# A change to a kernel

A Trainium2 kernel in Tile. Each change is traced through the code before it is run; then its result is given, and at the end why.

## The inputs

From the reference program:

~~~python
kernel_name = 'mk_prb_d2_jaxref_r4_730af6'
~~~

The reference program's inputs, by name, type and shape:

~~~text
L0_attn_x: float32 [1, 4096, 256]
L0_attn_W_q: float32 [256, 256]
L0_attn_W_k: float32 [256, 256]
L0_attn_W_v: float32 [256, 256]
L0_attn_W_g: float32 [256, 256]
L0_attn_W_o: float32 [256, 256]
L0_attn_log_decay: float32 [256]
L0_ffn_expert_sel: float32 [16, 256]
L0_ffn_keys: float32 [16, 256, 128]
L0_ffn_values: float32 [16, 128, 256]
L1_attn_Wg: float32 [4, 256, 256]
L1_attn_bg: float32 [4, 256]
L1_attn_Wv: float32 [4, 256, 256]
L1_attn_bv: float32 [4, 256]
L1_attn_Wd: float32 [4, 256, 256]
L1_attn_bd: float32 [4, 256]
L1_attn_gate_W: float32 [256, 4]
L1_ffn_gate_w: float32 [8, 256]
L1_ffn_gate_b: float32 [8]
L1_ffn_expert_bias: float32 [8]
L1_ffn_w1: float32 [8, 256, 1024]
L1_ffn_b1: float32 [8, 1024]
L1_ffn_w2: float32 [8, 1024, 256]
L1_ffn_b2: float32 [8, 256]
~~~

## The kernel

This version passes the check below.

~~~python
from contextlib import ExitStack
import numpy as np
import concourse.bass as bass
import concourse.tile as tile
from concourse import mybir
from concourse._compat import with_exitstack
from concourse.masks import make_identity, make_upper_triangular
F32 = mybir.dt.float32
I32 = mybir.dt.int32
AF = mybir.ActivationFunctionType
ALU = mybir.AluOpType
AX = mybir.AxisListType
P = 128
T, D = 4096, 256
DC = D // P
CHUNK = 32
TB = 512
NB = T // TB
NT = TB // P
NTT = T // P
E0, H0 = 16, 128
EG = 4
SG = 2
M = 4
E1, FF = 8, 1024
FC = FF // P
SL = 256
SN = SL // P
NS = (T + E1 * (SL - 1)) // SL
NG = M + E1
EPS = 1e-5
RG = T + SL
PADS = E1 * RG
PE = mybir.EngineType.PE
@with_exitstack
def tile_two_layers(
    ctx: ExitStack,
    tc: tile.TileContext,
    x: bass.AP,
    w_qkgvo: bass.AP,
    log_decay: bass.AP,
    e_sel: bass.AP,
    e_keys: bass.AP,
    e_vals: bass.AP,
    w_scan: bass.AP,
    b_scan: bass.AP,
    w_gate: bass.AP,
    gate_b: bass.AP,
    expert_bias: bass.AP,
    w1: bass.AP,
    b1: bass.AP,
    w2: bass.AP,
    b2: bass.AP,
    out: bass.AP,
):
    nc = tc.nc
    const = ctx.enter_context(tc.tile_pool(name="const", bufs=1))
    dram = ctx.enter_context(tc.tile_pool(name="dram", bufs=1, space=bass.MemoryType.DRAM))
    res = ctx.enter_context(tc.tile_pool(name="res", bufs=1))
    small = ctx.enter_context(tc.tile_pool(name="small", bufs=3))
    ident = const.tile([P, P], F32, name="ident")
    make_identity(nc, ident)
    before = const.tile([P, P], F32, name="before")
    make_upper_triangular(nc, before, val=1.0, diag=False)
    ones = const.tile([P, P], F32, name="ones")
    nc.gpsimd.memset(ones, 1.0)
    eps = const.tile([P, 1], F32, name="eps")
    nc.gpsimd.memset(eps, EPS)
    xs = {}
    def load_x(b):
        xs[b] = res.tile([P, NT, D], F32, name=f"x_{b}", tag="x", bufs=5)
        nc.sync.dma_start(out=xs[b], in_=x[b * TB : (b + 1) * TB, :].rearrange("(n p) d -> p n d", p=P))
    load_x(0)
    dec = const.tile([P, 1], F32, name="dec")
    nc.sync.dma_start(out=dec, in_=log_decay[0:1, 0:1].broadcast_to([P, 1]))
    nc.scalar.activation(dec, dec, AF.Sigmoid)
    step = const.tile([P, P], F32, name="step")
    nc.vector.tensor_scalar(step, ones, dec, None, ALU.mult)
    nc.vector.memset(step.rearrange("p (g c) -> p g c", c=CHUNK)[:, :, 0:1], 0.0)
    mask = const.tile([P, P], F32, name="mask")
    nc.vector.tensor_tensor_scan(mask, step, ident, 0.0, ALU.mult, ALU.add)
    last = res.tile([P, M, DC], F32, name="last")
    iota = const.tile([P, NS], I32, name="iota")
    nc.gpsimd.iota(iota, pattern=[[1, NS]], base=0, channel_multiplier=0)
    count = const.tile([P, NS], F32, name="count")
    nc.vector.tensor_copy(count, iota)
    rank = const.tile([P, E1], F32, name="rank")
    nc.vector.tensor_scalar(rank, count[:, :E1], -1.0, float(E1), ALU.mult, ALU.add)
    ids = const.tile([P, NTT], I32, name="ids")
    nc.gpsimd.iota(ids, pattern=[[P, NTT]], base=0, channel_multiplier=1)
    region = const.tile([P, E1], F32, name="region")
    nc.vector.tensor_scalar(region, count[:, :E1], float(RG), None, ALU.mult)
    run = const.tile([P, E1], F32, name="run")
    nc.vector.tensor_copy(run, region)
    keep = const.tile([P, E1, NT], F32, name="keep")
    nc.vector.memset(keep, 1.0)
    nc.vector.memset(keep[:, :, 0:1], 0.0)
    pad = const.tile([P, D + 1], F32, name="pad")
    nc.gpsimd.memset(pad, 0.0)
    nc.gpsimd.memset(pad[:, D : D + 1].bitcast(I32), T)
    sel_d = [dram.tile([E0, TB], F32, name=f"sel_d_{b}") for b in range(NB)]
    comb_d = [dram.tile([M, TB], F32, name=f"comb_d_{b}") for b in range(NB)]
    xs_d = dram.tile([PADS + SL, D + 1], F32, name="xs_d")
    base_d = dram.tile([T + 1, D], F32, name="base_d")
    def layernorm(xt, xn, mv, rstd):
        st = small.tile([P, NT, nc.vector.BN_STATS_DIM], F32, name="st")
        for n in range(NT):
            nc.vector.bn_stats(st[:, n, :], xt[:, n, :])
            nc.vector.bn_aggr(mv[:, n, :], st[:, n, :])
        sd = small.tile([P, NT], F32, name="sd")
        nc.scalar.activation(sd, mv[:, :, 1], AF.Sqrt, bias=eps)
        nc.vector.reciprocal(rstd, sd)
        for n in range(NT):
            nc.vector.tensor_scalar(
                xn[:, n, :D], xt[:, n, :], mv[:, n, 0:1], rstd[:, n : n + 1], ALU.subtract, ALU.mult
            )
    def transposed(ps, dst, src):
        for c in range(DC):
            pt = ps.tile([P, TB], F32, name="pt", tag="ps")
            for n in range(NT):
                nc.tensor.transpose(pt[:, n * P : (n + 1) * P], src[:, n, c * P : (c + 1) * P], ident)
            nc.scalar.copy(dst[:, c, :], pt)
            yield
    def first_max(wk, lg, nt, k, name):
        top = wk.tile([P, nt], F32, name=f"top_{name}")
        nc.vector.tensor_reduce(top, lg, AX.X, ALU.max)
        oh = wk.tile([P, nt, k], F32, name=f"oh_{name}")
        nc.vector.tensor_tensor(oh, lg, top.unsqueeze(2).broadcast_to([P, nt, k]), ALU.is_equal)
        nc.vector.tensor_tensor(oh, oh, rank[:, E1 - k :].unsqueeze(1).broadcast_to([P, nt, k]), ALU.mult)
        lead = wk.tile([P, nt], F32, name=f"lead_{name}")
        nc.vector.tensor_reduce(lead, oh, AX.X, ALU.max)
        nc.vector.tensor_tensor(oh, oh, lead.unsqueeze(2).broadcast_to([P, nt, k]), ALU.is_equal)
        return top, oh
    w_scan_sb = const.tile([P, 3, M, DC, D], F32, name="w_scan_sb")
    bs = const.tile([P, 3, M, DC], F32, name="bs")
    sk = ctx.enter_context(tc.tile_pool(name="scan", bufs=1))
    psc1 = ctx.enter_context(tc.tile_pool(name="ps_scan", bufs=3, space=bass.MemoryType.PSUM))
    xn1T = {}
    def scans(b):
        acc = sk.tile([P, DC, TB], F32, name=f"acc1_{b}", tag="acc1", bufs=2)
        sums[b] = acc
        for m in range(M):
            cb = sk.tile([P, TB], F32, name=f"cb_{b}_{m}", tag="cb", bufs=3)
            nc.sync.dma_start(out=cb, in_=comb_d[b][m : m + 1, :].broadcast_to([P, TB]))
            for ec in range(DC):
                pp = []
                for i in range(3):
                    p = psc1.tile([P, TB], F32, name=f"p{i}_{b}_{m}_{ec}", tag="sc")
                    for c in range(DC):
                        nc.tensor.matmul(
                            p, w_scan_sb[:, i, m, c, ec * P : (ec + 1) * P], xn1T[b][:, c, :],
                            start=(c == 0), stop=(c == DC - 1),
                        )
                    pp.append(p)
                acts = []
                for i, f in enumerate((AF.Sigmoid, AF.Tanh, AF.Sigmoid)):
                    t = sk.tile([P, TB], F32, name=f"act{i}_{b}_{m}_{ec}", tag=f"act{i}", bufs=2)
                    nc.scalar.activation(t, pp[i], f, bias=bs[:, i, m, ec : ec + 1])
                    acts.append(t)
                g, v, a = acts
                nc.vector.tensor_mul(v, g, v)
                nc.vector.tensor_scalar(a, a, 0.998, 0.001, ALU.mult, ALU.add)
                h = sk.tile([P, TB], F32, name=f"h_{b}_{m}_{ec}", tag="h", bufs=2)
                state = last[:, m, ec : ec + 1]
                nc.vector.tensor_tensor_scan(h, a, v, 0.0 if b == 0 else state, ALU.mult, ALU.add)
                if b + 1 < NB:
                    nc.gpsimd.tensor_copy(state, h[:, TB - 1 : TB])
                if m == 0:
                    nc.vector.tensor_mul(acc[:, ec, :], h, cb)
                else:
                    nc.vector.tensor_mul(h, h, cb)
                    nc.vector.tensor_add(acc[:, ec, :], acc[:, ec, :], h)
                yield
    sums = {}
    def scans_out(b):
        acc = sums.pop(b)
        for k in range(NT // 2):
            pt = psc1.tile([P, 2, D], F32, name=f"pt1_{b}_{k}", tag="sc")
            for i in range(2):
                for ec in range(DC):
                    n = 2 * k + i
                    nc.tensor.transpose(
                        pt[:, i, ec * P : (ec + 1) * P], acc[:, ec, n * P : (n + 1) * P], ident
                    )
            nc.vector.tensor_add(xs[b][:, 2 * k : 2 * k + 2, :], xs[b][:, 2 * k : 2 * k + 2, :], pt)
        nc.sync.dma_start(out=base_d[b * TB : (b + 1) * TB, :].rearrange("(n p) d -> p n d", p=P), in_=xs[b])
    def all_scans():
        for b in range(NB):
            yield from scans(b)
    UNITS = M * DC
    SCANS_AT = [(), (8, 10, 12, 14)] + [range(1, E0, 2)] * 5 + [(0, 1, 2, 3, 9, 11, 13, 15)]
    scan_steps = all_scans()
    steps_done = 0
    def scan_step(k=1):
        nonlocal steps_done
        for _ in range(k):
            if steps_done % UNITS == 2 and steps_done // UNITS - 1 in sums:
                scans_out(steps_done // UNITS - 1)
            next(scan_steps)
            steps_done += 1
    def rest_of(it):
        for _ in it:
            pass
    filled, written = [], []
    def apart(dma, others, reason):
        for other in others:
            tc.declare_no_dep(dma.ins, other.ins, reason=reason)
        others.append(dma)
    ctx.enter_context(tc.manual_schedule(engines={PE}))
    with ExitStack() as l0:
        wp = l0.enter_context(tc.tile_pool(name="w0", bufs=1))
        wk = l0.enter_context(tc.tile_pool(name="work0", bufs=1))
        ps = l0.enter_context(tc.tile_pool(name="ps0", bufs=3, space=bass.MemoryType.PSUM))
        pacc = l0.enter_context(tc.tile_pool(name="pacc", bufs=2, space=bass.MemoryType.PSUM))
        es = wp.tile([P, DC, E0], F32, name="es")
        nc.sync.dma_start(out=es, in_=e_sel)
        def load_w(i, pool, **kw):
            w = pool.tile([P, DC, D], F32, name=f"w5_{i}", **kw)
            nc.sync.dma_start(out=w, in_=w_qkgvo[i])
            return w
        wq, wkk = (load_w(i, wk, tag="selb", bufs=3) for i in (0, 1))
        wg, wv, wo = (load_w(i, wp) for i in (2, 3, 4))
        load_x(1)
        keys, vals = [], []
        for g in range(E0 // EG):
            k = wp.tile([P, EG, DC, H0], F32, name=f"keys_{g}")
            nc.sync.dma_start(out=k, in_=e_keys[:, g * EG : (g + 1) * EG])
            keys.append(k)
            v = wp.tile([P, EG, D], F32, name=f"vals_{g}")
            nc.sync.dma_start(out=v, in_=e_vals[:, g * EG : (g + 1) * EG])
            vals.append(v)
        gate_w_sb = const.tile([P, DC, NG], F32, name="gate_w_sb")
        nc.sync.dma_start(out=gate_w_sb, in_=w_gate)
        gbias = const.tile([P, 2, E1], F32, name="gbias")
        nc.sync.dma_start(out=gbias[:, 0, :], in_=gate_b.broadcast_to([P, E1]))
        nc.sync.dma_start(out=gbias[:, 1, :], in_=expert_bias.broadcast_to([P, E1]))
        def load_late():
            nc.gpsimd.dma_start(out=w_scan_sb, in_=w_scan)
            nc.gpsimd.dma_start(out=bs, in_=b_scan)
            for n in range(SN):
                nc.gpsimd.dma_start(out=xs_d[PADS + n * P : PADS + (n + 1) * P, :], in_=pad)
            nc.gpsimd.dma_start(out=base_d[T : T + 1, :], in_=pad[0:1, :D])
        wqk = wp.tile([P, DC, D], F32, name="wqk")
        def fold():
            raw = []
            for j, w in enumerate((wq, wkk)):
                r = wk.tile([P, DC, D], F32, name=f"raw_{j}", tag=("v", "og")[j])
                pt = ps.tile([P, DC, D], F32, name=f"ptw_{j}", tag="ps")
                for ec in range(DC):
                    for c in range(DC):
                        nc.tensor.transpose(
                            pt[:, ec, c * P : (c + 1) * P], w[:, c, ec * P : (ec + 1) * P], ident
                        )
                nc.vector.tensor_copy(r, pt)
                raw.append(r)
            pw = ps.tile([P, DC, D], F32, name="pw", tag="ps")
            for c in range(DC):
                for ec in range(DC):
                    nc.tensor.matmul(
                        pw[:, c, :], raw[0][:, ec, c * P : (c + 1) * P], raw[1][:, ec, :],
                        start=(ec == 0), stop=(ec == DC - 1),
                    )
            nc.vector.tensor_copy(wqk, pw)
        def norm0(b, out):
            xn = wk.tile([P, NT, D], F32, name=f"xn_{b}", tag="xn", bufs=2)
            mv = small.tile([P, NT, 2], F32, name="mv")
            rstd = small.tile([P, NT], F32, name="rstd")
            layernorm(xs[b], xn, mv, rstd)
            yield
            xnT = wk.tile([P, DC, TB], F32, name=f"xnT_{b}", tag="xnT", bufs=2)
            yield from transposed(ps, xnT, xn)
            for n in range(NT):
                nc.gpsimd.tensor_add(xs[b][:, n, :], xs[b][:, n, :], xn[:, n, :])
            psel = ps.tile([P, TB], F32, name=f"psel_{b}", tag="ps")
            for c in range(DC):
                nc.tensor.matmul(psel[:E0, :], es[:, c, :], xnT[:, c, :], start=(c == 0), stop=(c == DC - 1))
            sel = wk.tile([E0, TB], F32, name=f"sel_{b}", tag="sel", bufs=1)
            nc.scalar.activation(sel, psel[:E0, :], AF.Sigmoid)
            nc.sync.dma_start(out=sel_d[b], in_=sel)
            out[b] = xnT
            yield
        def attention0(b, xnT):
            proj = []
            for i, w in enumerate((wqk, wg)):
                t = wk.tile([P, DC, TB], F32, name=f"proj{i}_{b}", tag=f"proj{i}")
                for ec in range(DC):
                    pp = ps.tile([P, TB], F32, name=f"pp{i}_{b}_{ec}", tag="ps")
                    for c in range(DC):
                        nc.tensor.matmul(
                            pp, w[:, c, ec * P : (ec + 1) * P], xnT[:, c, :], start=(c == 0), stop=(c == DC - 1)
                        )
                    if i == 1:
                        nc.scalar.activation(t[:, ec, :], pp, AF.Sigmoid)
                    else:
                        nc.scalar.copy(t[:, ec, :], pp)
                proj.append(t)
            yT, gT = proj
            pst = ps.tile([P, NT, P], F32, name=f"pst_{b}", tag="ps")
            for n in range(NT):
                for c in range(DC):
                    nc.tensor.matmul(
                        pst[:, n, :], xnT[:, c, n * P : (n + 1) * P], yT[:, c, n * P : (n + 1) * P],
                        start=(c == 0), stop=(c == DC - 1),
                    )
            sT = wk.tile([P, NT, P], F32, name=f"sT_{b}", tag="sT")
            nc.vector.tensor_tensor(sT, pst, mask.unsqueeze(1).broadcast_to([P, NT, P]), ALU.mult)
            v = wk.tile([P, NT, D], F32, name=f"v_{b}", tag="v")
            for h in range(NT // 2):
                pv = ps.tile([P, 2, D], F32, name=f"pv_{b}_{h}", tag="ps")
                for k in range(2):
                    n = 2 * h + k
                    for c in range(DC):
                        nc.tensor.matmul(
                            pv[:, k, :], xnT[:, c, n * P : (n + 1) * P], wv[:, c, :],
                            start=(c == 0), stop=(c == DC - 1),
                        )
                nc.scalar.copy(v[:, 2 * h : 2 * h + 2, :], pv)
            yield
            og = wk.tile([P, DC, TB], F32, name=f"og_{b}", tag="og")
            for ec in range(DC):
                po = ps.tile([P, TB], F32, name=f"po_{b}_{ec}", tag="ps")
                for n in range(NT):
                    nc.tensor.matmul(
                        po[:, n * P : (n + 1) * P], v[:, n, ec * P : (ec + 1) * P], sT[:, n, :], start=True, stop=True
                    )
                nc.vector.tensor_tensor(og[:, ec, :], po, gT[:, ec, :], ALU.mult)
            yield og
        def experts0(b, xnT, og, beside):
            acc = [pacc.tile([P, 2, D], F32, name=f"acc_{b}_{h}", tag="acc") for h in range(NT // 2)]
            selb, rs = {}, {}
            def scores(e):
                g, j = divmod(e, EG)
                if e % SG == 0:
                    sb = wk.tile([P, SG, TB], F32, name=f"selb_{b}_{e}", tag="selb", bufs=3)
                    nc.sync.dma_start(out=sb, in_=sel_d[b][e : e + SG, :].partition_broadcast(P))
                    selb[e // SG] = sb
                psc = ps.tile([P, TB], F32, name=f"psc_{b}_{e}", tag="ps")
                for c in range(DC):
                    nc.tensor.matmul(psc, keys[g][:, j, c, :], xnT[:, c, :], start=(c == 0), stop=(c == DC - 1))
                rs[e] = wk.tile([P, TB], F32, name=f"rs_{b}_{e}", tag="rs", bufs=3)
                nc.vector.scalar_tensor_tensor(rs[e], psc, 0.0, selb[e // SG][:, e % SG, :], ALU.max, ALU.mult)
            def into(n, lhsT, rhs, first, stop):
                nc.tensor.matmul(
                    acc[n // 2][:, n % 2, :], lhsT, rhs, start=first and n % 2 == 0, stop=stop, skip_group_check=True
                )
            scores(0)
            for n in range(NT):
                for c in range(DC):
                    into(n, og[:, c, n * P : (n + 1) * P], wo[:, c, :], c == 0, False)
            scores(1)
            for e in range(E0):
                if e + 2 < E0:
                    scores(e + 2)
                g, j = divmod(e, EG)
                for n in range(NT):
                    into(n, rs[e][:, n * P : (n + 1) * P], vals[g][:, j, :], False, e == E0 - 1)
                for step in beside.get(e, ()):
                    step()
            for h in range(NT // 2):
                at = xs[b][:, 2 * h : 2 * h + 2, :]
                nc.vector.tensor_add(at, at, acc[h])
        def norm1(b):
            xn = wk.tile([P, NT, D + 1], F32, name=f"xn1_{b}", tag="xn1", bufs=2)
            mv = small.tile([P, NT, 2], F32, name="mv")
            rstd = small.tile([P, NT], F32, name="rstd")
            layernorm(xs[b], xn, mv, rstd)
            nc.gpsimd.tensor_copy(xn[:, :, D : D + 1].bitcast(I32), ids[:, b * NT : (b + 1) * NT].unsqueeze(2))
            yield
            xn1T[b] = res.tile([P, DC, TB], F32, name=f"xn1T_{b}", tag="xn1T", bufs=2)
            yield from transposed(ps, xn1T[b], xn)
            pl = ps.tile([P, NT, NG], F32, name=f"pl_{b}", tag="ps")
            for n in range(NT):
                for c in range(DC):
                    nc.tensor.matmul(
                        pl[:, n, :], xn1T[b][:, c, n * P : (n + 1) * P], gate_w_sb[:, c, :],
                        start=(c == 0), stop=(c == DC - 1),
                    )
            lg = small.tile([P, NT, NG], F32, name="lg")
            nc.vector.tensor_copy(lg, pl)
            for k in range(2):
                nc.vector.tensor_tensor(
                    lg[:, :, M:], lg[:, :, M:], gbias[:, k, :].unsqueeze(1).broadcast_to([P, NT, E1]), ALU.add
                )
            v1, oh1 = first_max(small, lg[:, :, :M], NT, M, "m1")
            rest = small.tile([P, NT, M], F32, name="rest")
            nc.vector.scalar_tensor_tensor(rest, oh1, -3.0e38, lg[:, :, :M], ALU.mult, ALU.add)
            v2, oh2 = first_max(small, rest, NT, M, "m2")
            ex = small.tile([P, NT], F32, name="ex")
            nc.vector.tensor_sub(ex, v2, v1)
            nc.scalar.activation(ex, ex, AF.Exp)
            den = small.tile([P, NT], F32, name="den")
            nc.vector.tensor_scalar(den, ex, 1.0, None, ALU.add)
            nc.vector.reciprocal(den, den)
            nc.vector.tensor_mul(ex, ex, den)
            comb = small.tile([P, M, NT], F32, name="comb")
            comb_v = comb.rearrange("p m n -> p n m")
            nc.vector.tensor_tensor(comb_v, oh1, den.unsqueeze(2).broadcast_to([P, NT, M]), ALU.mult)
            nc.vector.tensor_tensor(oh2, oh2, ex.unsqueeze(2).broadcast_to([P, NT, M]), ALU.mult)
            nc.vector.tensor_add(comb_v, comb_v, oh2)
            _, oh = first_max(small, lg[:, :, M:], NT, E1, "e")
            yield
            pct = ps.tile([P, P], F32, name=f"pct_{b}", tag="ps")
            nc.tensor.transpose(pct[: M * NT, :], comb.rearrange("p m n -> p (m n)"), ident)
            combT = small.tile([M * NT, P], F32, name="combT")
            nc.vector.tensor_copy(combT, pct[: M * NT, :])
            nc.sync.dma_start(out=comb_d[b].rearrange("m (n p) -> (m n) p", p=P), in_=combT)
            pr = ps.tile([P, 2, NT, E1], F32, name=f"pr_{b}", tag="ps")
            for k, w in enumerate((before, ones)):
                nc.tensor.matmul(
                    pr[:, k].rearrange("p n e -> p (n e)"), w, oh.rearrange("p n e -> p (n e)"), start=True, stop=True
                )
            tot = small.tile([P, E1, NT], F32, name="tot")
            nc.vector.tensor_copy(tot, pr[:, 1].rearrange("p n e -> p e n"))
            upto = small.tile([P, E1, NT], F32, name="upto")
            nc.vector.tensor_tensor_scan(
                upto.rearrange("p e n -> p (e n)"), keep.rearrange("p e n -> p (e n)"),
                tot.rearrange("p e n -> p (e n)"), 0.0, ALU.mult, ALU.add,
            )
            nc.vector.tensor_sub(tot, upto, tot)
            nc.vector.tensor_tensor(tot, tot, run.unsqueeze(2).broadcast_to([P, E1, NT]), ALU.add)
            row = small.tile([P, NT, E1], F32, name="row")
            nc.vector.tensor_tensor(row, pr[:, 0], tot.rearrange("p e n -> p n e"), ALU.add)
            nc.vector.tensor_mul(row, row, oh)
            pos = small.tile([P, NT], F32, name="pos")
            nc.vector.tensor_reduce(pos, row, AX.X, ALU.add)
            pos_i = small.tile([P, NT], I32, name="pos_i")
            nc.vector.tensor_copy(pos_i, pos)
            nc.vector.tensor_add(run, run, upto[:, :, NT - 1])
            for n in range(NT):
                to = nc.gpsimd.indirect_dma_start(
                    out=xs_d, out_offset=bass.IndirectOffsetOnAxis(ap=pos_i[:, n : n + 1], axis=0),
                    in_=xn[:, n, :], in_offset=None,
                )
                apart(to, filled, "tokens' rows differ")
            yield
        xnT = {}
        rest_of(norm0(0, xnT))
        fold()
        for b in range(NB):
            att = attention0(b, xnT[b])
            next(att)
            if b + 1 < NB:
                ahead = norm0(b + 1, xnT)
                next(ahead)
            if b > 0:
                back = norm1(b - 1)
                next(back)
            og = next(att)
            if b + 2 < NB:
                load_x(b + 2)
            if b == 1:
                load_late()
            beside = {e: [] for e in range(E0)}
            if b > 0:
                for e in (0, 1, 2, 7):
                    beside[e].append(lambda: next(back))
            if b + 1 < NB:
                for e in (3, 4, 5):
                    beside[e].append(lambda: next(ahead))
            for e in SCANS_AT[b]:
                beside[e].append(scan_step)
            experts0(b, xnT[b], og, beside)
        back = norm1(NB - 1)
        next(back)
        scan_step(2)
        next(back)
        next(back)
        next(back)
        scan_step(2)
        rest_of(back)
    wk = ctx.enter_context(tc.tile_pool(name="work1", bufs=1))
    ps = ctx.enter_context(tc.tile_pool(name="ps1", bufs=5, space=bass.MemoryType.PSUM))
    NC = T // SL
    cnt = wk.tile([P, E1], F32, name="cnt")
    nc.vector.tensor_sub(cnt, run, region)
    starts = wk.tile([P, NS], F32, name="starts")
    nc.vector.tensor_scalar(starts, count, float(SL), None, ALU.mult)
    above = wk.tile([P, E1, NC], F32, name="above")
    nc.vector.tensor_tensor(
        above, cnt.unsqueeze(2).broadcast_to([P, E1, NC]),
        starts[:, :NC].unsqueeze(1).broadcast_to([P, E1, NC]), ALU.is_gt,
    )
    slots = wk.tile([P, E1], F32, name="slots")
    nc.vector.tensor_reduce(slots, above, AX.X, ALU.add)
    ends = wk.tile([P, E1], F32, name="ends")
    nc.vector.tensor_tensor_scan(ends, ones[:, :E1], slots, 0.0, ALU.mult, ALU.add)
    past = wk.tile([P, NS, E1], F32, name="past")
    nc.vector.tensor_tensor(
        past, ends.unsqueeze(1).broadcast_to([P, NS, E1]), count.unsqueeze(2).broadcast_to([P, NS, E1]), ALU.is_le
    )
    owner = wk.tile([P, NS], F32, name="owner")
    nc.vector.tensor_reduce(owner, past, AX.X, ALU.add)
    nc.vector.tensor_scalar(owner, owner, float(E1 - 1), None, ALU.min)
    owner_i = wk.tile([P, NS], I32, name="owner_i")
    nc.vector.tensor_copy(owner_i, owner)
    lead = wk.tile([P, E1], F32, name="lead")
    nc.vector.tensor_sub(lead, slots, ends)
    nc.vector.tensor_scalar(lead, lead, float(SL), None, ALU.mult)
    nc.vector.tensor_add(lead, lead, region)
    more = wk.tile([P, E1 - 1], F32, name="more")
    nc.vector.tensor_sub(more, lead[:, 1:], lead[:, : E1 - 1])
    part = wk.tile([P, NS, E1 - 1], F32, name="part")
    nc.vector.tensor_tensor(
        part, past[:, :, : E1 - 1], more.unsqueeze(1).broadcast_to([P, NS, E1 - 1]), ALU.mult
    )
    at = wk.tile([P, NS], F32, name="at")
    nc.vector.tensor_reduce(at, part, AX.X, ALU.add)
    nc.vector.tensor_add(at, at, starts)
    none = wk.tile([P, NS], F32, name="none")
    nc.vector.tensor_scalar(none, at, -1.0, float(PADS), ALU.mult, ALU.add)
    nc.vector.tensor_mul(none, none, past[:, :, E1 - 1])
    nc.vector.tensor_add(at, at, none)
    at_i = wk.tile([P, NS], I32, name="at_i")
    nc.vector.tensor_copy(at_i, at)
    run_i = wk.tile([P, E1], I32, name="run_i")
    nc.vector.tensor_copy(run_i, run)
    w = {}
    def weights(j):
        e = nc.sync.value_load(owner_i[0:1, j : j + 1], min_val=0, max_val=E1 - 1)
        w1s = wk.tile([P, DC, FF], F32, name=f"w1s_{j}", tag="w1s", bufs=2)
        nc.sync.dma_start(out=w1s, in_=w1[bass.ds(e, 1)].rearrange("o p c f -> p (o c) f"))
        w2s = wk.tile([P, FC, D], F32, name=f"w2s_{j}", tag="w2s", bufs=2)
        nc.sync.dma_start(out=w2s, in_=w2[bass.ds(e, 1)].rearrange("o p c d -> p (o c) d"))
        b1s = wk.tile([P, FC], F32, name=f"b1s_{j}", tag="b1s", bufs=2)
        nc.sync.dma_start(out=b1s, in_=b1[bass.ds(e, 1)].rearrange("o p c -> p (o c)"))
        b2s = wk.tile([P, D], F32, name=f"b2s_{j}", tag="b2s", bufs=2)
        nc.sync.dma_start(out=b2s, in_=b2[bass.ds(e, 1), :].broadcast_to([P, D]))
        w[j] = w1s, w2s, b1s, b2s
    def fill():
        for e in range(E1):
            r = nc.sync.value_load(run_i[0:1, e : e + 1], min_val=e * RG, max_val=e * RG + T)
            for n in range(SN):
                to = nc.sync.dma_start(out=xs_d[bass.ds(r + n * P, P), :], in_=pad)
                apart(to, filled, "an expert's next rows are no token's")
    rows = {}
    def slot_rows(j):
        r = nc.sync.value_load(at_i[0:1, j : j + 1], min_val=0, max_val=PADS)
        xr = wk.tile([P, SN, D + 1], F32, name=f"xr_{j}", tag="xr", bufs=4)
        nc.sync.dma_start(out=xr, in_=xs_d[bass.ds(r, SL), :].rearrange("(n p) d -> p n d", p=P))
        rows[j] = xr
    def slot(j):
        w1s, w2s, b1s, b2s = w.pop(j)
        xr = rows.pop(j)
        px = ps.tile([P, DC, SL], F32, name=f"px_{j}", tag="ps")
        for c in range(DC):
            for n in range(SN):
                nc.tensor.transpose(px[:, c, n * P : (n + 1) * P], xr[:, n, c * P : (c + 1) * P], ident)
        xT = wk.tile([P, DC, SL], F32, name=f"xT_{j}", tag="xT", bufs=2)
        nc.vector.tensor_copy(xT, px)
        yield
        hT = wk.tile([P, FC, SL], F32, name=f"hT_{j}", tag="hT", bufs=2)
        for f in range(FC):
            ph = ps.tile([P, SL], F32, name=f"ph_{j}_{f}", tag="ps")
            for c in range(DC):
                nc.tensor.matmul(
                    ph, w1s[:, c, f * P : (f + 1) * P], xT[:, c, :], start=(c == 0), stop=(c == DC - 1)
                )
            if f % 2 == 0:
                nc.scalar.activation(hT[:, f, :], ph, AF.Relu, bias=b1s[:, f : f + 1])
            else:
                nc.vector.tensor_scalar(hT[:, f, :], ph, b1s[:, f : f + 1], 0.0, ALU.add, ALU.max)
        yield
        y = wk.tile([P, SN, D], F32, name=f"y_{j}", tag="y", bufs=3)
        for n in range(SN):
            idx = bass.IndirectOffsetOnAxis(ap=xr[:, n, D : D + 1].bitcast(I32), axis=0)
            br = wk.tile([P, D], F32, name=f"br_{j}_{n}", tag="br", bufs=4)
            nc.gpsimd.indirect_dma_start(out=br, out_offset=None, in_=base_d, in_offset=idx)
            nc.vector.tensor_add(br, br, b2s)
            py = ps.tile([P, D], F32, name=f"py_{j}_{n}", tag="ps")
            for f in range(FC):
                nc.tensor.matmul(
                    py, hT[:, f, n * P : (n + 1) * P], w2s[:, f, :], start=(f == 0), stop=(f == FC - 1)
                )
            nc.vector.tensor_add(y[:, n, :], py, br)
            to = nc.gpsimd.indirect_dma_start(
                out=out, out_offset=idx, in_=y[:, n, :], in_offset=None, bounds_check=T - 1, oob_is_err=False
            )
            apart(to, written, "tokens' rows differ")
        yield
    weights(0)
    fill()
    for j in range(3):
        slot_rows(j)
    weights(1)
    scan_step(NB * UNITS - steps_done)
    cur = slot(0)
    next(cur)
    for j in range(NS):
        next(cur)
        if j == 0:
            scans_out(NB - 1)
        if j + 1 < NS:
            ahead = slot(j + 1)
            next(ahead)
        rest_of(cur)
        if j + 2 < NS:
            if j + 3 < NS:
                slot_rows(j + 3)
            weights(j + 2)
        cur = ahead
def _laid_out(inputs):
    a = {k: np.asarray(v) for k, v in inputs.items()}
    def rows(w):
        w = w.reshape(*w.shape[:-2], -1, P, w.shape[-1])
        return np.swapaxes(w, -3, -2)
    qkgvo = [a[f"L0_attn_W_{k}"].T for k in "qkgvo"]
    scan = np.stack([a[f"L1_attn_W{k}"] for k in "gvd"])
    bias = np.stack([a[f"L1_attn_b{k}"] for k in "gvd"])
    return {
        "x": a["L0_attn_x"].reshape(T, D),
        "w_qkgvo": rows(np.stack(qkgvo)),
        "log_decay": a["L0_attn_log_decay"].reshape(1, D),
        "e_sel": rows(a["L0_ffn_expert_sel"].T),
        "e_keys": np.moveaxis(rows(a["L0_ffn_keys"]), 1, 0),
        "e_vals": np.moveaxis(a["L0_ffn_values"], 1, 0),
        "w_scan": np.moveaxis(rows(scan), 2, 0),
        "b_scan": np.moveaxis(bias.reshape(3, M, DC, P), 3, 0),
        "w_gate": rows(np.concatenate([a["L1_attn_gate_W"], a["L1_ffn_gate_w"].T], axis=1)),
        "gate_b": a["L1_ffn_gate_b"].reshape(1, E1),
        "expert_bias": a["L1_ffn_expert_bias"].reshape(1, E1),
        "w1": rows(a["L1_ffn_w1"]),
        "b1": np.swapaxes(a["L1_ffn_b1"].reshape(E1, FC, P), 1, 2),
        "w2": rows(a["L1_ffn_w2"]),
        "b2": a["L1_ffn_b2"],
    }
def kernel(**inputs):
    import concourse.bacc as bacc
    from concourse.bass_utils import run_bass_kernel_spmd
    nc = bacc.Bacc("TRN2", target_bir_lowering=False, num_devices=1)
    arrays, args = {}, []
    for name, a in _laid_out(inputs).items():
        a = np.ascontiguousarray(a)
        arrays[f"in_{name}_dram"] = a
        args.append(
            nc.dram_tensor(f"in_{name}_dram", a.shape, mybir.dt.from_np(a.dtype), kind="ExternalInput").ap()
        )
    args.append(nc.dram_tensor("out_dram", (T, D), F32, kind="ExternalOutput").ap())
    with tile.TileContext(nc) as tc:
        tile_two_layers(tc, *args)
    r = run_bass_kernel_spmd(nc, [arrays], core_ids=[0])
    return r.results[0]["out_dram"].reshape(1, T, D)
~~~

## The check

Each version is built for the chip and then run in the instruction-level simulator with its race detector on. The run must end, and the outputs must be finite and agree with the reference within bounds. A version can fail by a data race, a semaphore race, a deadlock, NaN or inf, wrong values, a read of memory that it has not written, or a refusal by the build. The simulator fills memory that was never written with NaN and refuses most reads of bytes that still belong to an earlier tile. Tile gives a tile its slot at its first write; tiles of one tag take their slots in the order in which the code first writes them, while other ready work may be reordered; a deadlock over slots is found when the kernel is built.

## Change 1, to the kernel above

~~~diff
--- before.py
+++ after.py
@@ -512,6 +512,8 @@
     nc.vector.tensor_add(at, at, none)
     at_i = wk.tile([P, NS], I32, name="at_i")
     nc.vector.tensor_copy(at_i, at)
+    used_i = wk.tile([P, 1], I32, name="used_i")
+    nc.vector.tensor_copy(used_i, ends[:, E1 - 1 :])
     run_i = wk.tile([P, E1], I32, name="run_i")
     nc.vector.tensor_copy(run_i, run)
     w = {}
@@ -585,7 +587,11 @@
     scan_step(NB * UNITS - steps_done)
     cur = slot(0)
     next(cur)
+    used = nc.values_load(used_i[0:1, 0:1], min_val=1, max_val=NS)
+    taken = ExitStack()
     for j in range(NS):
+        if j >= T // SL:
+            taken.enter_context(tc.If(used > j))
         next(cur)
         if j == 0:
             scans_out(NB - 1)
@@ -598,6 +604,7 @@
                 slot_rows(j + 3)
             weights(j + 2)
         cur = ahead
+    taken.close()
 def _laid_out(inputs):
     a = {k: np.asarray(v) for k, v in inputs.items()}
     def rows(w):
~~~

### Trace

1. The diff, hunk by hunk.
- Hunk 1 adds `used_i`, an I32 `[P, 1]` tile in `work1`, written by VectorE from `ends[:, E1 - 1 :]`.
- Hunk 2 loads `used` from `used_i[0:1, 0:1]` with bounds 1 and `NS`, and opens `tc.If(used > j)` on an `ExitStack` for each `j >= T // SL`. The blocks nest. They enclose tags `ps` (5 PSUM banks), `xT`, `hT`, `y`, `br`, `xr`, `w1s`, `w2s`, `b1s`, `b2s`.
- Hunk 3 closes all the blocks after the loop.

2. Constants. `NS = (4096 + 8*255) // 256 = 6136 // 256 = 23`; `T // SL = 16`. Blocks open at j = 16 to 22, seven deep. Trips 0 to 15 stay outside, `scans_out(NB - 1)` at j = 0 among them.

3. `used_i`. Is it written before it is read? `ends` is written by `tensor_tensor_scan(ends, ones[:, :E1], slots, ...)`, the copy reads column 7, shape `[128, 1]`, and `values_load` comes later in the code. The operands are SBUF on VectorE, fp32 to int32 of a small whole number. Its VectorE neighbours, the copies into `at_i` and `run_i`, touch other tiles.

4. Value of `used`. `slots[e]` counts starts 0, 256, ..., 3840 below `cnt[e]`, which is ceil(cnt/256). The counts sum to 4096, so the sum is at least 16 and at most floor(6136/256) = 23. The bounds 1 and 23 hold.

5. Does a skipped trip hold tokens? `past[j, 7] = ends[7] <= j` is 1 exactly for j >= `used`, and `none` then moves `at` to `PADS`. Those rows carry id `T`, and the scatter drops them through `bounds_check=T - 1, oob_is_err=False`. So the skipped slots add nothing to `out`.

6. Is a used slot finished before the skip? Trip j runs `next(cur)` (hT), `next(ahead)` (xT of j+1), `rest_of(cur)` (gather, `py`, scatter). With `used = 19`: trips 16, 17, 18 run; trip 18 scatters slot 18, forms `xT_19`, loads `xr_21` and weights 20, all unused. Trip 19 is skipped with all inner trips. With `used = 16`: trip 15 scatters slot 15 outside any block. With `used = 23`: trip 22 runs; there `ahead` is still slot 22's generator, and nothing uses it afterwards.

7. Can an executed read depend on a skipped write? Trip j reads `xT_j` (trip j-1), weights j (trip j-2), `xr_{j+1}` (trip j-2), `xr_j` (trip j-3). All are earlier trips, and nesting means trip j runs only if every earlier trip ran. After `taken.close()` nothing reads these tiles.

8. Slots at the block boundary. An `If` body is scheduled as a unit, so the question is whether a tile written outside and last read inside blocks an allocation that must come first.
- `w1s` and its siblings, `bufs=2`: before If(16), tiles 16 and 17 hold both slots; 17 was written at trip 15 into the slot of 15, whose readers lie in trip 15. Inside, tile 18 needs the slot of 16, whose last reader is earlier in trip 16. The order of code satisfies it.
- `xr`, `bufs=4`: 16, 17, 18 live at entry, one slot free after trip 15. `xr_19` takes it at trip 16. `xr_20` at trip 17 needs the slot of `xr_16`, last read by the scatter of trip 16. `xr_18` crosses three boundaries; its slot is wanted by `xr_22` at trip 19, after trip 18.
- `xT`, `bufs=2`: `xT_16` is live at entry, `xT_17` takes the other slot; `xT_18` needs the slot read in trip 16.
- `ps`: `px_16` is evacuated by `tensor_copy(xT, px)` in trip 15, so no PSUM tile crosses a boundary.
Each allocation follows its freeing reader in code order. Whether the builder releases a tile from an outer scope inside the block or only at its end is not printed; in the second case `w1s_18` would have no slot and the build would find a deadlock.

9. Cross-boundary declarations. `apart(to, written, ...)` declares scatters inside a block independent of those outside. Token rows differ per slot and pad rows are dropped, so no row of `out` gets two writes. `tc.manual_schedule(engines={PE})` stays open around the blocks; PE instructions keep code order inside each trip. `value_load` results in `weights` and `slot_rows` are used within the same call, so only `used` crosses blocks. The library code of `tc.manual_schedule` and `value_load` is not printed.

10. Weighing. No printed line yields a race, an unwritten read or a lost token. The riskiest new access is `weights(18)` inside If(16) overwriting the slot of `w1s_16`; it is closed by `next(cur)` and `rest_of(cur)` preceding `weights(j + 2)` in the same trip. A slot deadlock or refusal at build over nested blocks remains possible, but rests on unseen builder behaviour. The version is expected to pass.

Verdict before the run: it passes the check (chance of passing: 62 in 100).

### Result

The version deadlocked.

~~~text
DeadlockException: Deadlock detected!
Tile w1s_18_6872 (needed by I-6873, InstDMACopy from kernel.py::523) is waiting for a slot of tag 'w1s' of pool 'work1' (bufs=2); all of that tag's slots are held by w1s_16_6661, w1s_17_6766.
If the tiles on a line above must be live at the same time, raise bufs= for their tag or give some of them another tag.
  line 645, in kernel: with tile.TileContext(nc) as tc:
~~~

## Trying a fix

Step 8 names this fault in its second case. `w1s_16` and `w1s_17`, written outside `tc.If(used > 16)`, hold both slots (`bufs=2`) when `w1s_18` needs one inside. A repair must keep every rotating tile of a conditional slot within its own block, for all tags.

~~~diff
--- before.py
+++ after.py
@@ -593,13 +593,17 @@
         if j >= T // SL:
             taken.enter_context(tc.If(used > j))
+            slot_rows(j)
+            weights(j)
+            cur = slot(j)
+            next(cur)
         next(cur)
         if j == 0:
             scans_out(NB - 1)
-        if j + 1 < NS:
+        if j + 1 < NC:
             ahead = slot(j + 1)
             next(ahead)
         rest_of(cur)
-        if j + 2 < NS:
-            if j + 3 < NS:
+        if j + 2 < NC:
+            if j + 3 < NC:
                 slot_rows(j + 3)
             weights(j + 2)
~~~

With `NC` = 16, trips 0 to 15 prepare only slots 0 to 15. Each later trip loads rows and weights and finishes its slot before the next block opens, so no `w1s`, `xr` or `xT` tile crosses a boundary. Buffer counts and space are unchanged. The remaining risk is in what the deadlock hid: seven nested blocks, their registers, and the synchronisation where a skipped block joins. That risk is moderate, and passing is somewhat more likely. Chance of passing: 62 in 100.

The patched version passed the check.

The run confirms that a block's own tiles avoid the slot deadlock and that seven nested blocks pass; the patched version was not run on a chip. The patch cures the fault for the check and keeps the skipping. It gives up preparing slots 16 to 22 during earlier trips. "A repair must keep every rotating tile" is too strong: the message also offers "raise bufs= for their tag".

## Why change 1 failed

The message, read with the code, shows the deciding rule: a tile that took its slot outside a block and is still read inside it does not hand that slot to a tile first written inside, even where its last reader comes earlier in the code. Its release likely waits for the whole block, which waits for the slot. The original kernel had no block, so the release followed trip 16's matmuls.

On a chip. The build stops while the instructions are being ordered, so no program exists and nothing reaches a chip.

The trace in hindsight. Step 8 stated the outcome as its second case, but closed the `w1s` line with "The order of code satisfies it." Its own premise, "An `If` body is scheduled as a unit", argued against freeing the slot at the last reader. The printed code showed both slots taken at entry, their readers inside blocks that may be skipped, and a third tile first written inside.

Step 10 is therefore false in calling `weights(18)` closed by `next(cur)` and `rest_of(cur)`. Step 8's closures for `xr_20`, `xr_22` and `xT_18` rest on the same assumption and likely fail too (not run). In the patched version none of these tiles crosses a block boundary.

The counts hold: `NS` = 23, blocks at 16 to 22, and the trip numbers of steps 6 to 8. The trace named no second fault, and the patched version showed none.

To carry over. When a change wraps later trips of a pipelined loop in `tc.If`, count for each tag the slots held at entry by tiles written outside and read inside, and treat them as not freed within the block. If a tile of that tag is first written inside and no other slot is free, expect a deadlock at build.
